# A change to a kernel

A Trainium2 kernel in raw Bass. Each change is traced through the code before it is run; then its result is given, and at the end why.

## The inputs

From the reference program:

~~~python
kernel_name = 'mk_prb_d2_jaxref_r8_a083d4'
~~~

The reference program's inputs, by name, type and shape:

~~~text
L0_attn_hidden_states: float32 [8, 256, 512]
L0_attn_Wqkv: float32 [512, 544]
L0_attn_Wo: float32 [512, 512]
L0_ffn_A: float32 [4, 16, 512]
L0_ffn_B: float32 [4, 512, 16]
L0_ffn_Wr: float32 [4, 512]
L1_attn_Wq: float32 [512, 16, 32]
L1_attn_bq: float32 [16, 32]
L1_attn_Wk: float32 [512, 16, 1]
L1_attn_bk: float32 [16, 1]
L1_attn_Wv: float32 [512, 16, 1]
L1_attn_bv: float32 [16, 1]
L1_ffn_gate_wq: int32 [1792, 512]
L1_ffn_gate_scale: float32 [1792]
L1_ffn_up_wq: int32 [1792, 512]
L1_ffn_up_scale: float32 [1792]
L1_ffn_down_wq: int32 [512, 1792]
L1_ffn_down_scale: float32 [512]
~~~

## The kernel

This version passes the check below. Parts that the changes do not touch are left out, as marked.

~~~python
import math
from contextlib import ExitStack
import numpy as np
import concourse.bass as bass
from concourse import mybir
P = 128
BATCH, SEQ, HID = 8, 256, 512
NH, HD = 32, 16
CHUNK = 512
NCH = BATCH * SEQ // CHUNK
NT = CHUNK // P
NK = HID // P
NB = CHUNK // SEQ
HG = 4
NHG = NH // HG
NE, LR = 4, 16
INTER = 1792
NI = INTER // P
EPS = 1e-5
SCALE = HD ** -0.5
LORA_SCALE = 16.0 / math.sqrt(16.0)
PART_Q = [0, 0, 1, 0, 2, 1]
PART_K = [0, 1, 0, 2, 0, 1]
R_ALIBI = 6 * HD
R_MAX = R_ALIBI + 6
ROWS = R_MAX + 3
TOKC = 2 * HD + NE + NE * LR
C_V, C_L, C_M = HD, 2 * HD, 2 * HD + NE
C1 = 3 * HD
VC = 3 * HD + 1
XS = 256.0
HS = 2.0 ** -17
TR = 4
NJ = SEQ // TR
JT = P // TR
XSLOTS = 6
PSLOTS = 6
F32, BF16, F16, I32 = mybir.dt.float32, mybir.dt.bfloat16, mybir.dt.float16, mybir.dt.int32
ALU = mybir.AluOpType
ACT = mybir.ActivationFunctionType
AX = mybir.AxisListType
def max_groups():
    out, j = [], 0
    while j < NJ:
        n = 8
        while j + n > NJ or n * TR * (j + n) > 512:
            n -= 1
        out.append((j, n))
        j += n
    return out
N_FFN = 2 * NK + 4
MAXG = max_groups()
NMG = len(MAXG)
COST = {"xT0": 1.05, "tok": 1.8, "kT": 0.25, "q": 3.5, "pv": 0.65, "attT": 0.5, "out": 4.4, "xT1": 0.95, "tok1": 1.15,
        "gate": 1.75, "up": 1.75, "half": 3.05, "down": 3.05}
def cost(step):
    if step[0] == "exp":
        return 0.22 if step[3] == 1 else 0.44
    if step[0] == "max":
        j0, count = MAXG[step[2]]
        return 0.06 + count * max(0.085, TR * (j0 + count) / 2400 + 0.015)
    return COST.get(step[0], 0.0)
def item(step, due=None, after=None, gap=0.0):
    return step, due, after, gap
class Order:
    def __init__(self):
        self.now, self.end, self.steps = 0.0, {}, []
    def put(self, step):
        start = self.now
        self.now += cost(step)
        self.end[step] = self.now
        self.steps.append((self.now, step))
    def ready(self, it):
        step, due, after, gap = it
        if after is None:
            return 0.0
        return self.end[after] + gap if after in self.end else math.inf
    def merge(self, timed, filler, ahead):
        timed, filler = [list(t) for t in timed], [list(f) for f in filler]
        open_half = None
        while any(timed) or any(filler):
            heads = [t for t in timed if t and (self.ready(t[0]) <= self.now)
                     and not (open_half and t[0][0][0] in ("xT1", "tok1"))]
            heads.sort(key=lambda t: t[0][1])
            fill = [f for f in filler if f and self.ready(f[0]) <= self.now
                    and not (open_half and f[0][0][0] in B_STEPS and f[0][0] != open_half)]
            if heads and heads[0][0][1] <= self.now:
                track = heads[0]
            elif fill:
                track = fill[0]
            elif heads and heads[0][0][1] <= self.now + ahead:
                track = heads[0]
            else:
                waits = [max(self.ready(t[0]), t[0][1] - ahead) for t in timed if t] + [self.ready(f[0]) for f in filler if f]
                assert min(waits) < math.inf, [t[0] for t in timed + filler if t]
                self.now = min(w for w in waits if w > self.now)
                continue
            step = track.pop(0)[0]
            self.put(step)
            if step[0] == "half":
                open_half = ("down",) + step[1:]
            if step == open_half:
                open_half = None
B_STEPS = ("xT1", "tok1", "gate", "up", "half", "down")
KEPT = 3
LAST = 2 * NCH - 1
def attention_track(i, t0, slot, tail=None):
    out = []
    for g in range(NHG):
        t = t0 + slot * g
        out += [item(("exp", i, g, 0), t, ("nm", i), 6.0 if g == 0 else 0.0), item(("exp", i, g, 1), t + 0.25 * slot)]
        if g:
            out += [item(("pv", i, g - 1), t + 0.45 * slot, ("exp", i, g - 1, 2), 4.0)]
        elif i:
            out += [item(("pv", i - 1, NHG - 1), t + 0.45 * slot, ("exp", i - 1, NHG - 1, 2), 4.0)]
        out += [item(("exp", i, g, 2), t + 0.65 * slot)]
    if i + 2 <= LAST:
        out += [item(("gather", i + 2), t0 + slot * NHG)]
    return out
def max_track(i, t0, t1):
    first = ("gather", i)
    total = sum(cost(("max", i, n)) for n in range(NMG))
    out, spent = [], 0.0
    for n in range(NMG):
        out += [item(("max", i, n), t0 + (t1 - t0) * spent / total, first if n == 0 else None, 12.0 if i > 1 else 0.0)]
        spent += cost(("max", i, n))
    return out + [item(("nm", i), t1)]
def query_track(c, t0, t1):
    steps = [(("x_load", c), ("mix", c - 1), 0.0)] + [(("ln0", c, t), ("x_load", c) if t == 0 else None, 2.5) for t in range(NT)]
    steps += [(("xn0", c, t), ("ln0", c, t), 2.0) for t in range(NT)]
    steps += [(("xT0", c, t), ("xn0", c, t), 1.2) for t in range(NT)]
    steps += [(("tok", c, 0), ("xT0", c, 1), 0.8), (("q", c, 0), ("xT0", c, 3), 0.8), (("tok", c, 1), None, 0.0),
              (("q", c, 1), None, 0.0), (("kT", c), ("tok", c, 1), 3.0), (("q", c, 2), None, 0.0), (("q", c, 3), None, 0.0)]
    total = sum(cost(s[0]) for s in steps)
    out, spent = [], 0.0
    for step, after, gap in steps:
        out.append(item(step, t0 + (t1 - t0) * spent / total, after, gap))
        spent += cost(step)
    return out
def tail_items(i):
    c, t0 = i // 2, 2 * (i % 2)
    out = [item(("attT", i, 0), None, ("pv", i, NHG - 1), 1.8), item(("attT", i, 1)), item(("attT", i, 2)),
           item(("out", i, 0), None, ("attT", i, 2), 0.9), item(("ln1", c, t0)), item(("out", i, 1)),
           item(("ln1", c, t0 + 1))]
    return out
def norm_items(i):
    c, t0 = i // 2, 2 * (i % 2)
    blocked = ("up", c - 1, NI - 1)
    out = []
    for t in (t0, t0 + 1):
        out += [item(("xn1", c, t), None, blocked if (c and t == 0) else ("ln1", c, t), 0.0 if c and t == 0 else 2.0)]
    out += [item(("xT1", c, t), None, ("xn1", c, t), 1.2) for t in (t0, t0 + 1)]
    return out + [item(("tok1", c, i % 2), None, ("xT1", c, t0 + 1), 2.0)]
def gate_up(c):
    out = []
    for n in range(NI):
        out += [item(("gate", c, n), None, ("xT1", c, 3) if n == 0 else None, 2.0), item(("up", c, n))]
        if n in (1, 2, 3, 4):
            out += [item(("att%d" % n, c))]
    return out
def down(c):
    out = []
    for t in range(NT):
        out += [item(("half", c, t), None, ("up", c, NI - 1) if t == 0 else None, 0.0), item(("down", c, t))]
    return out
def at_due(items, t0, t1):
    total = sum(cost(it[0]) for it in items) + 0.01
    out, spent = [], 0.0
    for step, due, after, gap in items:
        out.append(item(step, t0 + (t1 - t0) * spent / total, after, gap))
        spent += cost(step)
    return out
def schedule():
    o = Order()
    for s in [("start",), ("x_load", 0), ("consts",)]:
        o.put(s)
    o.now = 8.0
    for t in range(NT):
        o.put(("ln0", 0, t))
        o.now += 0.9
        if t:
            o.put(("xn0", 0, t - 1))
            o.now += 0.7
    o.put(("xn0", 0, NT - 1))
    o.put(("tables",))
    for s in [("xT0", 0, t) for t in range(NT)]:
        o.put(s)
    o.now += 1.0
    for s in [("tok", 0, 0), ("q", 0, 0), ("tok", 0, 1), ("q", 0, 1), ("mix", 0), ("kT", 0),
              ("q", 0, 2), ("store", 2), ("q", 0, 3), ("store", 3), ("gather", 0), ("gather", 1)]:
        o.put(s)
    t = o.now
    o.merge([max_track(0, t + 12.0, t + 25.0)], [query_track(1, t, t + 22.0)], 4.0)
    for c in range(NCH):
        t = o.now
        timed = []
        kept = down(c - 2)[-KEPT:] if c >= 2 else []
        chain = []
        load = [item(("x1_load", c, 0)), item(("x1_load", c, 1))]
        late = ([item(("x1_load", c, 2), None, ("down", c - 1, 0), 4.0), item(("x1_load", c, 3), None, ("down", c - 1, 1), 4.0)] if c else
                [item(("x1_load", c, 2)), item(("x1_load", c, 3))])
        if c:
            tail = tail_items(2 * c - 1)
            load[0] = item(load[0][0], None, kept[-1][0] if kept else None)
            chain += tail[:3] + [item(("mix", c))] + tail[3:] + norm_items(2 * c - 1) + load + gate_up(c - 1) + down(c - 1)[:-KEPT] + late
        else:
            chain += [item(("late_loads",), t + 1.0)] + [item(("ffn_load", n), t + 10.0 + 4.0 * n) for n in range(N_FFN)]
            timed_loads = [item(s[0], t + 20.0) for s in load + late] + [item(("setup",), t + 50.0)]
        query = query_track(c + 1, 0, 1) if c and c + 1 < NCH else []
        total = sum(cost(it[0]) for it in chain + kept + query)
        total += sum(cost(("exp", 0, 0, w)) for w in range(3)) * 2 * NHG + 2 * NHG * cost(("pv", 0, 0))
        total += sum(cost(("max", 0, n)) for n in range(NMG)) * (2 if c + 1 < NCH else 1)
        total += sum(cost(it[0]) for it in tail_items(0) + norm_items(0))
        total = max(total, 2 * NHG * 4.6)
        slot = total / (2 * NHG)
        half = total / 2
        timed += [attention_track(2 * c, t, slot) + attention_track(2 * c + 1, t + half, slot)]
        for b in range(NB):
            if 2 * c + b < LAST:
                timed += [max_track(2 * c + b + 1, t + half * b + 13.0, t + half * (b + 1) - 7.0)]
        if query:
            timed += [query_track(c + 1, t + 0.12 * total, t + 0.45 * total)]
        timed += [at_due(tail_items(2 * c), t + half + 0.7 * slot, t + half + 2.5 * slot)
                  + at_due(norm_items(2 * c), t + total - 3.5 * slot, t + total - 0.5 * slot)]
        if c:
            o.merge(timed, [chain, kept], 8.0)
        else:
            o.merge(timed + [chain, timed_loads], [], 0.5)
    c = NCH - 1
    i = LAST
    chain = [item(("pv", i, NHG - 1), None, ("exp", i, NHG - 1, 2), 3.0)] + tail_items(i) + norm_items(i) + gate_up(c) + down(c)
    o.merge([], [chain, down(c - 1)[-KEPT:]], 0.0)
    assert len(o.steps) == len(set(o.steps))
    return o.steps
TIMED = schedule()
STEPS = [step for _, step in TIMED]
LAG = {"ACT": {"store": 5.0, "gather": 5.5, "gate": 0.1, "up": 1.9, "mix": 1.0},
       "DVE": {"q": 1.0, "exp": 2.4, "gate": 1.1, "up": 0.2, "xT1": 0.9, "pv": 0.1, "att2": 0.5, "att3": 1.5, "tok": 0.1},
       "POOL": {"q": 2.0, "exp": 1.6, "up": 3.0, "ln0": 0.9, "ln1": 0.9},
       "SP": {"q": 5.0, "late_loads": 8.0, "nm": 3.0, "down": 2.0}, "PE": {}}
def order_of(engine):
    lag = LAG[engine]
    return [step for _, step in sorted(TIMED, key=lambda ts: ts[0] + lag.get(ts[1][0], 0.0))]
POOL_OF = {"xT0": "A", "tok": "A", "kT": "A", "q": "A", "pv": "A", "attT": "A", "out": "A",
           "xT1": "B", "tok1": "B", "gate": "B", "up": "B", "half": "B", "max": "M", "exp": "E"}
USE = {}
for _kind in "ABME":
    for _n, _s in enumerate([s for s in STEPS if POOL_OF.get(s[0]) == _kind]):
        USE[_s] = (_kind, _n)
def build(nc, x, wqkv, wo, lora_a, lora_b, wr, wq1, bq1, wk1, bk1, wv1, bv1,
          gate_w, gate_s, up_w, up_s, down_w, down_s, q_rows, k_cols, mask, ident_f, ident_b, tri, out):
    with ExitStack() as ctx:
        def sb(name, shape, dt):
            return ctx.enter_context(nc.sbuf_tensor(name, shape, dt))
        def sem(name):
            return ctx.enter_context(nc.semaphore(name))
        def bank(name):
            return ctx.enter_context(nc.psum_tensor(name, [P, 512], F32))
        identf = sb("identf", [P, P], F32)
        identb = sb("identb", [P, P], BF16)
        identp = sb("identp", [P, P], BF16)
        maskb = sb("maskb", [P, P], BF16)
        blk = sb("blk", [P, 8], F32)
        sel = sb("sel", [P, TR], F32)
        selb = sb("selb", [P, NH, TR], BF16)
        mwin = sb("mwin", [P, 8, 32], BF16)
        tri_sb = sb("tri_sb", [P, NE, NE], F32)
        wq_sb = sb("wq_sb", [P, NK, HID], F32)
        wtok = sb("wtok", [P, NK, TOKC], F32)
        wo_sb = sb("wo_sb", [P, NK + 1, HID], F32)
        w48 = sb("w48", [P, NK, 3, C1], BF16)
        bias48 = sb("bias48", [P, C1], F32)
        wgu = sb("wgu", [P, 2, NK, INTER], F16)
        wd = sb("wd", [P, NI, HID], F16)
        sg = sb("sg", [P, NI], F32)
        su = sb("su", [P, NI], F32)
        sgx = sb("sgx", [P, NI], F32)
        sux = sb("sux", [P, NI], F32)
        cmax = sb("cmax", [P, 4], F32)
        dsb = sb("dsb", [P, HID], F32)
        xa = sb("xa", [P, NT, HID], F32)
        xT = xa[:, :, :].rearrange("p t (k n) -> p t k n", k=NK)
        st0 = sb("st0", [P, NT, 6], F32)
        mv0 = sb("mv0", [P, NT, 2], F32)
        rs0 = sb("rs0", [P, NT], F32)
        mhalf = sb("mhalf", [P, NT], F32)
        qs = sb("qs", [P, 2, 3, CHUNK], BF16)
        rq = sb("rq", [P, CHUNK], F32)
        kc = sb("kc", [P, NT, ROWS], BF16)
        kres = sb("kres", [P, NT, HD], F32)
        kk = sb("kk", [ROWS, 2, CHUNK], BF16)
        vv = sb("vv", [P, 2, NT, VC], BF16)
        vres = sb("vres", [P, NT, HD], F32)
        qq = sb("qq", [ROWS, NB, NH, SEQ], BF16)
        mx = sb("mx", [P, NB, NJ], F32)
        nres = sb("nres", [P, NJ], F32)
        nmp = sb("nmp", [P, NB, 3, NJ], BF16)
        e32 = sb("e32", [P, 2, CHUNK], F32)
        probs = sb("probs", [P, PSLOTS, 2, CHUNK], F16)
        rden = sb("rden", [P, 2 * HG], F32)
        osum = sb("osum", [P, 2 * HG, HD], F32)
        attn = sb("attn", [P, 2, HID], F32)
        midz = sb("midz", [P, NT, P], F32)
        attnT = sb("attnT", [P, NK + 1, SEQ], F32)
        lm = sb("lm", [P, NT, NE + NE * LR], F32)
        gate = sb("gate", [P, NT, NE], F32)
        gsum = sb("gsum", [P, NT], F32)
        gmx = sb("gmx", [P, NT], F32)
        gex = sb("gex", [P, NT, NE], F32)
        gcmp = sb("gcmp", [P, NT, NE, NE], F32)
        geq = sb("geq", [P, NT, NE, NE], F32)
        grk = sb("grk", [P, NT, NE], F32)
        x1 = sb("x1", [P, XSLOTS, HID], F32)
        st1 = sb("st1", [P, NT, 6], F32)
        mv1 = sb("mv1", [P, NT, 2], F32)
        rs1 = sb("rs1", [P, NT], F32)
        xs = sb("xs", [P, NT, 2, NK, P], F16)
        xs_flat = xs[:, :, :, :, :].rearrange("p t a k n -> p (t a k n)")
        xn1 = [xs_flat[:, t * 2 * HID:(t + 1) * 2 * HID].bitcast(F32) for t in range(NT)]
        wq1_st = xs_flat.bitcast(F32).rearrange("p (k d h) -> p k d h", k=NK, h=NH)
        t48 = sb("t48", [P, NT, C1], F32)
        kext = sb("kext", [P, 2, NT], F32)
        o1 = sb("o1", [P, NT, HD], F32)
        hbuf = sb("hbuf", [P, 2, NI, CHUNK], F16)
        S = hbuf[:, 1, NI - 4:NI, :].rearrange("p i n -> p (i n)").bitcast(F32)\
            .rearrange("p (t d e) -> p t d e", t=NT, d=HD)
        ebuf = sb("ebuf", [P, 2, CHUNK], F32)
        hf = sb("hf", [P, 2, CHUNK], F32)
        w48f = ebuf[:, 0, 0:NK * C1].rearrange("p (k n) -> p k n", k=NK)
        sprod = ebuf[:, 1, 0:NI]
        spare = hbuf[:, :, NI - 5, :].bitcast(F32)
        m1 = spare[:, 1, 0:2 * NT * HD].rearrange("p (a t d) -> p a t d", a=2, t=NT)
        den1 = spare[:, 1, 2 * NT * HD:3 * NT * HD].rearrange("p (t d) -> p t d", t=NT)
        ytmp = hf[:, 0, :]
        bq_st = ytmp.rearrange("p (d h) -> p d h", h=NH)
        w48r = hf[:, 1, 0:NK * C1].rearrange("p (k n) -> p k n", k=NK)
        pos_nat = probs[0:3 * NH, 0, 0, 0:SEQ].bitcast(BF16)
        pos_perm = probs[0:3 * NH, 1, 0, 0:SEQ].bitcast(BF16)
        BANKS = {k: [bank(f"{k}_bank0"), bank(f"{k}_bank1")] for k in "ABME"}
        s_x = [sem(f"x_tile{t}_loaded") for t in range(NT)]
        s_id, s_wt, s_wq, s_const = sem("identity_loaded"), sem("wtok_loaded"), sem("wq_loaded"), sem("constants_loaded")
        s_tri, s_wo, s_w1 = sem("tri_loaded"), sem("wo_loaded"), sem("layer1_small_loaded")
        s_qrow, s_posin, s_pos, s_posq = sem("slope_rows"), sem("pos_loaded"), sem("pos_permuted"), sem("pos_rows_placed")
        s_init, s_ffn = sem("pool_constants_set"), sem("ffn_weights_loaded")
        s_tab = sem("mask_tables_ready")
        s_cmax, s_call, s_wprep = sem("scale_product_ready"), sem("scale_maximum_ready"), sem("layer1_operands_ready")
        s_var0, s_eps0, s_rs0, s_xn0 = sem("variance0"), sem("variance0_plus_eps"), sem("rstd0"), sem("xn0_ready")
        s_var1, s_eps1, s_rs1, s_xn1 = sem("variance1"), sem("variance1_plus_eps"), sem("rstd1"), sem("xn1_ready")
        FULL = {k: [sem(f"{k}_bank0_full"), sem(f"{k}_bank1_full")] for k in "ABME"}
        FREE = {k: [sem(f"{k}_bank0_used"), sem(f"{k}_bank1_used")] for k in "ABME"}
        s_qh, s_qm, s_qp = sem("q_high"), sem("q_middle"), sem("q_low")
        s_qd = [sem(f"q_tile{m}_in_dram") for m in range(NK)]
        s_gather = [sem(f"q_batch{b}_gathered") for b in range(NB)]
        s_kc = sem("k_columns_ready")
        s_gd, s_ge, s_gated = sem("gate_differences"), sem("gate_exp"), sem("lora_middle_gated")
        s_norm = sem("attention_normalised")
        s_nmp = sem("max_parts_ready")
        s_nmrow = [sem(f"max_rows_placed{b}") for b in range(NB)]
        s_lo01, s_lo2 = sem("probs_low_by_pool"), sem("probs_low_by_vector")
        s_x1 = [sem(f"x1_slot{n}_loaded") for n in range(XSLOTS)]
        s_xh = sem("xs_high_ready")
        s_o1, s_x1o = sem("attention1_ready"), sem("attention1_added")
        s_sd, s_se, s_att1 = sem("scores1_ready"), sem("scores1_exp"), sem("attention1_done")
        s_sig, s_hh, s_hl = sem("gate_tanh"), sem("h_high_ready"), sem("h_low_ready")
        s_y = sem("y_ready")
        s_out = [sem(f"y_slot{n}_stored") for n in range(XSLOTS)]
        d_v = sem("vector_chain")
        def at_least(eng, s, v):
            if v > 0:
                eng.wait_ge(s, v)
        def psum(*step):
            kind, n = USE[step]
            return BANKS[kind][n % 2]
        def full(*step):
            kind, n = USE[step]
            return FULL[kind][n % 2]
        def free(*step):
            kind, n = USE[step]
            return FREE[kind][n % 2]
        def wait_full(eng, *step):
            kind, n = USE[step]
            eng.wait_ge(FULL[kind][n % 2], n // 2 + 1)
        def wait_free(eng, *step):
            kind, n = USE[step]
            at_least(eng, FREE[kind][n % 2], n // 2)
        def wait_used(eng, *step):
            kind, n = USE[step]
            eng.wait_ge(FREE[kind][n % 2], n // 2 + 1)
        def run(engine, steps):
            for name, *args in order_of(engine):
                if name in steps:
                    steps[name](*args)
        x_v = x.rearrange("(c t p) h -> c p t h", p=P, t=NT)
        out_v = out.rearrange("(c t p) h -> c p t h", p=P, t=NT)
        q_dram = nc.dram_tensor("q_parts", [NH * HD, 3, NB, SEQ], BF16).ap()
        block = ctx.enter_context(nc.Block())
        kp = "(k p) n -> p k n"
        layer1_small = [(wq1_st, wq1.rearrange("(k p) d h -> p k d h", p=P)),
                        (bq_st, bq1.partition_broadcast(P)),
                        (bias48[:, HD:2 * HD], bk1.partition_broadcast(P)),
                        (bias48[:, 2 * HD:C1], bv1.partition_broadcast(P)),
                        (w48f[:, :, HD:2 * HD], wk1.rearrange(kp, p=P)),
                        (w48f[:, :, 2 * HD:C1], wv1.rearrange(kp, p=P)),
                        (sg[:, :], gate_s), (su[:, :], up_s), (dsb[:, :], down_s.partition_broadcast(P))]
        N_GATHER = len(PART_Q)
        def store_tile(eng, c, m):
            eng.wait_ge(s_qp, c * NK + m + 1)
            eng.dma_start(q_dram[m * P:(m + 1) * P, :, :, :],
                          qs[:, m % 2, :, :].rearrange("p a (b t) -> p a b t", b=NB)).then_inc(s_qd[m], 16)
        def gather_heads(eng, i, tiles, parts, g0):
            c, b = i // 2, i % 2
            for m in tiles:
                eng.wait_ge(s_qd[m], 16 * (c + 1))
            h0, h1 = 8 * tiles[0], 8 * (tiles[-1] + 1)
            for g, part in enumerate(parts, g0):
                eng.dma_start(qq[HD * g:HD * g + HD, b, h0:h1, :],
                              q_dram[h0 * HD:h1 * HD, part, b, :].rearrange("(h d) t -> d h t", d=HD))\
                   .then_inc(s_gather[b], 16)
        @block.sync
        def _(sp):
            def x_load(c):
                if c:
                    wait_full(sp, "q", c - 1, NK - 1)
                for t in range(NT):
                    sp.dma_start(xa[:, t, :], x_v[c][:, t, :]).then_inc(s_x[t], 16)
                    if c == 0 and t == 0:
                        sp.dma_start(identf[:, :], ident_f).then_inc(s_id, 16)
            def consts():
                sp.dma_start(kc[:, :, R_ALIBI:ROWS], k_cols).then_inc(s_const, 16)
                sp.dma_start(identb[:, :], ident_b).then_inc(s_const, 16)
                sp.dma_start(maskb[:, :], mask).then_inc(s_const, 16)
                sp.dma_start(pos_nat, q_rows[3:6, :, 0:SEQ].rearrange("a h t -> (a h) t")).then_inc(s_posin, 16)
                for b in range(NB):
                    sp.dma_start(qq[R_ALIBI:R_ALIBI + 3, b, :, :], q_rows[0:3, :, 0:SEQ]).then_inc(s_qrow, 16)
            def tables():
                sp.wait_ge(s_pos, 1)
                for b in range(NB):
                    for a in range(3):
                        sp.dma_start(qq[R_ALIBI + 3 + a:R_ALIBI + 4 + a, b, :, :],
                                     pos_perm[a * NH:(a + 1) * NH, :]).then_inc(s_posq, 16)
            def q(c, m):
                if c or m < 2:
                    store_tile(sp, c, m)
            def gather(i):
                c, b = i // 2, i % 2
                if i == 0:
                    gather_heads(sp, 0, (0, 1), PART_Q, 0)
                    gather_heads(sp, 0, (2, 3), PART_Q[0:3], 0)
                    return
                if c:
                    wait_full(sp, "exp", i - 2, NHG - 1, 2)
                gather_heads(sp, i, (0, 1, 2, 3), PART_Q, 0)
            def late_loads():
                sp.dma_start(wo_sb[:, 0:NK, :], wo.rearrange(kp, p=P)).then_inc(s_wo, 16)
                sp.dma_start(wo_sb[0:NE * LR, NK, :], lora_b).then_inc(s_wo, 16)
                for dst, src in layer1_small:
                    sp.dma_start(dst, src).then_inc(s_w1, 16)
            def nm(i):
                b = i % 2
                sp.wait_ge(s_nmp, i + 1)
                for part in range(3):
                    sp.dma_start(qq[R_MAX + part:R_MAX + part + 1, b, :, :].rearrange("o h (r j) -> o (h r) j", r=TR),
                                 nmp[:, b, part, :]).then_inc(s_nmrow[b], 16)
            def x1_load(c, t):
                T = NT * c + t
                at_least(sp, s_out[T % XSLOTS], 16 * (T // XSLOTS))
                sp.dma_start(x1[:, T % XSLOTS, :], x_v[c][:, t, :]).then_inc(s_x1[T % XSLOTS], 16)
            def down(c, t):
                T = NT * c + t
                sp.wait_ge(s_y, T + 1)
                sp.dma_start(out_v[c][:, t, :], x1[:, T % XSLOTS, :]).then_inc(s_out[T % XSLOTS], 16)
            run("SP", {"x_load": x_load, "consts": consts, "tables": tables, "q": q, "gather": gather,
                       "late_loads": late_loads, "nm": nm, "x1_load": x1_load, "down": down})
            for n in range(XSLOTS):
                sp.wait_ge(s_out[n], 16 * len(range(n, NT * NCH, XSLOTS)))
        @block.gpsimd
        def _(pool):
            def start():
                pool.memset(mhalf[:, :], -0.5).then_inc(s_init, 1)
                pool.memset(vv[:, :, :, 3 * HD:VC], 1.0).then_inc(s_init, 1)
                pool.wait_ge(s_init, 2)
                pool.memset(wo_sb[NE * LR:P, NK, :], 0.0).then_inc(s_init, 1)
                pool.wait_ge(s_init, 3)
                pool.memset(midz[:, :, NE * LR:P], 0.0).then_inc(s_init, 1)
                pool.wait_ge(s_init, 4)
            def ffn_load(n):
                k = n // 2
                if n < 2 * NK:
                    pool.dma_start(wgu[:, n % 2, k, :], (gate_w, up_w)[n % 2][k * P:(k + 1) * P, :]).then_inc(s_ffn, 16)
                else:
                    cols = slice((n - 2 * NK) * INTER, (n - 2 * NK + 1) * INTER)
                    pool.dma_start(wd[:, :, :].rearrange("p i n -> p (i n)")[:, cols], down_w[:, cols]).then_inc(s_ffn, 16)
            def rstd(n, t, s_var, mv, rs, s_eps, s_rs):
                pool.wait_ge(s_var, n + 1)
                pool.tensor_scalar(rs[:, t:t + 1], mv[:, t, 1:2], EPS, None, ALU.add).then_inc(s_eps, 1)
                pool.wait_ge(s_eps, n + 1)
                pool.tensor_tensor(rs[:, t:t + 1], rs[:, t:t + 1], mhalf[:, t:t + 1], ALU.pow).then_inc(s_rs, 1)
            def ln0(c, t):
                rstd(NT * c + t, t, s_var0, mv0, rs0, s_eps0, s_rs0)
            def ln1(c, t):
                rstd(NT * c + t, t, s_var1, mv1, rs1, s_eps1, s_rs1)
            def setup():
                pool.wait_ge(s_cmax, 1)
                pool.partition_all_reduce(cmax[:, 1:2], cmax[:, 0:1], P, bass.bass_isa.ReduceOp.max).then_inc(s_call, 1)
            def q(c, m):
                wait_used(pool, "q", c, m)
                pool.tensor_scalar(qs[:, m % 2, 1, :], rq[:, :], 1.0, None, ALU.mult).then_inc(s_qm, 1)
                pool.wait_ge(s_qm, c * NK + m + 1)
                pool.tensor_tensor(qs[:, m % 2, 2, :], rq[:, :], qs[:, m % 2, 1, :], ALU.subtract).then_inc(s_qp, 1)
            def exp(i, g, w):
                u = 3 * (i * NHG + g) + w
                if w < 2:
                    wait_used(pool, "exp", i, g, w)
                    pool.tensor_tensor(probs[:, u % PSLOTS, 1, :], e32[:, u % 2, :], probs[:, u % PSLOTS, 0, :],
                                       ALU.subtract).then_inc(s_lo01, 1)
            def att4(c):
                pool.wait_ge(s_o1, c + 1)
                for t in range(NT):
                    x1v = x1[:, (NT * c + t) % XSLOTS, :].rearrange("p (d h) -> p d h", h=NH)
                    pool.tensor_tensor(x1v, x1v, o1[:, t, :].unsqueeze(2).broadcast_to([P, HD, NH]),
                                       ALU.add).then_inc(s_x1o, 1)
            def up(c, i):
                pool.wait_ge(s_hh, c * NI + i + 1)
                pool.tensor_tensor(hbuf[:, 1, i, :], hf[:, i % 2, :], hbuf[:, 0, i, :], ALU.subtract).then_inc(s_hl, 1)
            run("POOL", {"start": start, "ffn_load": ffn_load, "ln0": ln0, "ln1": ln1, "setup": setup, "q": q, "exp": exp,
                         "att4": att4, "up": up})
        @block.scalar
        def _(act):
            def start():
                act.dma_start(wtok[:, :, 0:C_L], wqkv[:, HID:HID + 2 * HD].rearrange(kp, p=P)).then_inc(s_wt, 16)
                act.dma_start(wtok[:, :, C_L:C_M], wr.rearrange(kp, p=P)).then_inc(s_wt, 16)
                act.dma_start(wtok[:, :, C_M:TOKC], lora_a.rearrange(kp, p=P)).then_inc(s_wt, 16)
                act.dma_start(wq_sb[:, :, :], wqkv[:, 0:HID].rearrange(kp, p=P)).then_inc(s_wq, 16)
                act.dma_start(tri_sb[:, :, :], tri).then_inc(s_tri, 16)
            def store(m):
                store_tile(act, 0, m)
            def gather(i):
                if i == 0:
                    gather_heads(act, 0, (2, 3), PART_Q[3:6], 3)
            def xT0(c, t):
                wait_full(act, "xT0", c, t)
                act.activation(xa[:, t, :], psum("xT0", c, t)[:, :], ACT.Copy).then_inc(free("xT0", c, t), 1)
            def q(c, m):
                n = c * NK + m
                wait_full(act, "q", c, m)
                if n >= 2:
                    act.wait_ge(s_qd[(m - 2) % NK], 16 * ((n - 2) // NK + 1))
                act.activation(qs[:, m % 2, 0, :].rearrange("p (b r j) -> p b r j", b=NB, r=TR),
                               psum("q", c, m)[:, :].rearrange("p (b j r) -> p b r j", b=NB, r=TR), ACT.Copy,
                               scale=SCALE).then_inc(s_qh, 1)
            def kT(c):
                wait_full(act, "kT", c)
                act.activation(kk[:, c % 2, :], psum("kT", c)[0:ROWS, 0:NT * P // 2].bitcast(BF16), ACT.Copy)\
                   .then_inc(free("kT", c), 1)
            def mix(c):
                act.wait_ge(s_gd, c + 1)
                act.activation(gex[:, :, :], gex[:, :, :], ACT.Exp).then_inc(s_ge, 1)
            def exp(i, g, w):
                n = i * NHG + g
                u = 3 * n + w
                if n and w < 2:
                    act.wait_ge(s_lo01, 2 * n) if w == 0 else act.wait_ge(s_lo2, n)
                elif w == 2:
                    act.wait_ge(s_lo01, 2 * n + 1)
                if u >= PSLOTS:
                    last = (u - PSLOTS) // 3
                    wait_full(act, "pv", last // NHG, last % NHG)
                wait_full(act, "exp", i, g, w)
                act.activation(e32[:, u % 2, :], psum("exp", i, g, w)[:, :], ACT.Exp)
                act.activation(probs[:, u % PSLOTS, 0, :], psum("exp", i, g, w)[:, :], ACT.Exp)\
                   .then_inc(free("exp", i, g, w), 1)
            def attT(i, k):
                wait_full(act, "attT", i, k)
                if i:
                    wait_full(act, "out", i - 1, 1)
                if k < 2:
                    act.activation(attnT[:, 2 * k:2 * k + 2, :].rearrange("p k (t j r) -> p (k t) j r", t=2, r=TR),
                                   psum("attT", i, k)[:, :].rearrange("p (x r j) -> p x j r", x=4, r=TR),
                                   ACT.Copy).then_inc(free("attT", i, k), 1)
                else:
                    act.activation(attnT[:, NK, :], psum("attT", i, k)[:, 0:SEQ], ACT.Copy)\
                       .then_inc(free("attT", i, k), 1)
            def xT1(c, t):
                wait_full(act, "xT1", c, t)
                act.activation(xs[:, t, 0, :, :].rearrange("p k n -> p (k n)"), psum("xT1", c, t)[:, :], ACT.Copy,
                               scale=XS).then_inc(s_xh, 1)
            def att2(c):
                act.wait_ge(s_sd, c + 1)
                act.activation(S[:, :, :, :], S[:, :, :, :], ACT.Exp, scale=SCALE).then_inc(s_se, 1)
            def up(c, i):
                wait_used(act, "up", c, i)
                act.activation(hbuf[:, 0, i, :], hf[:, i % 2, :], ACT.Copy).then_inc(s_hh, 1)
            def gate_(c, i):
                if c == 0 and i == 0:
                    act.wait_ge(s_wprep, 1)
                wait_full(act, "gate", c, i)
                if i >= 2:
                    wait_used(act, "gate", c, i - 2)
                act.activation(ebuf[:, i % 2, :], psum("gate", c, i)[:, :], ACT.Tanh, scale=sgx[:, i:i + 1])\
                   .then_inc(s_sig, 1)
            run("ACT", {"start": start, "store": store, "gather": gather, "xT0": xT0, "q": q, "kT": kT, "mix": mix, "exp": exp, "attT": attT,
                        "xT1": xT1, "att2": att2, "gate": gate_, "up": up})
        @block.tensor
        def _(pe):
            def xT0(c, t):
                if c == 0 and t == 0:
                    pe.wait_ge(s_id, 16)
                pe.wait_ge(s_xn0, NT * c + t + 1)
                wait_free(pe, "xT0", c, t)
                for k in range(NK):
                    mm = pe.transpose(psum("xT0", c, t)[:, k * P:(k + 1) * P], xa[:, t, k * P:(k + 1) * P], identf[:, :])
                mm.then_inc(full("xT0", c, t), 1)
            def tok(c, w):
                if c == 0 and w == 0:
                    pe.wait_ge(s_wt, 48)
                wait_used(pe, "xT0", c, 2 * w + 1)
                wait_used(pe, "xT0", c, 2 * w)
                wait_free(pe, "tok", c, w)
                for t in (0, 1):
                    for k in range(NK):
                        mm = pe.matmul(psum("tok", c, w)[:, t * TOKC:(t + 1) * TOKC], xT[:, 2 * w + t, k, :],
                                       wtok[:, k, :], start=(k == 0), stop=(k == NK - 1))
                mm.then_inc(full("tok", c, w), 1)
            def kT(c):
                pe.wait_ge(s_kc, 2 * c + 2)
                if c == 0:
                    pe.wait_ge(s_const, 48)
                wait_free(pe, "kT", c)
                kb = psum("kT", c)[0:ROWS, 0:NT * P // 2].bitcast(BF16)
                for t in range(NT):
                    mm = pe.transpose(kb[:, t * P:(t + 1) * P], kc[:, t, :], identb[:, :])
                mm.then_inc(full("kT", c), 1)
            def q(c, m):
                if c == 0 and m == 0:
                    pe.wait_ge(s_wq, 16)
                    for t in range(NT):
                        wait_used(pe, "xT0", c, t)
                wait_free(pe, "q", c, m)
                for k in range(NK):
                    mm = pe.matmul(psum("q", c, m)[:, :].rearrange("p (t n) -> p t n", t=NT),
                                   wq_sb[:, k, m * P:(m + 1) * P], xT[:, :, k, :], start=(k == 0), stop=(k == NK - 1))
                mm.then_inc(full("q", c, m), 1)
            def max_(i, n):
# ... lines 644 to 649 left out
                if i == 0 and n == 0:
                    pe.wait_ge(s_tab, 2)
                    pe.wait_ge(s_qrow, 16 * NB)
                    pe.wait_ge(s_posq, 48 * NB)
                wait_free(pe, "max", i, n)
                acc = psum("max", i, n)[:, 0:count * width].rearrange("p (g k) -> p g k", g=count)
                pe.matmul(acc[:, :, TR * j0:width], selb[:, :, :].rearrange("p h r -> p (h r)"),
                          mwin[:, 0:count, 0:TR * count], start=True, stop=False, skip_group_check=True)
                for g in range(count):
                    mm = pe.matmul(acc[:, g, :],
                                   qq[0:R_MAX, b, :, :].rearrange("p h (r j) -> p (h r) j", r=TR)[:, :, j0 + g],
                                   kk[0:R_MAX, c % 2, b * SEQ:b * SEQ + width], start=False, stop=True,
                                   skip_group_check=True)
                mm.then_inc(full("max", i, n), 1)
            def exp(i, g, w):
# ... lines 665 to 674 left out
                pe.matmul(acc[:, :].rearrange("p (h r j) -> p h r j", h=HG, r=TR),
                          kk[0:ROWS, c % 2, b * SEQ + kt * P:b * SEQ + (kt + 1) * P],
                          qv[:, :, :, qt * JT:(qt + 1) * JT],
                          start=(kt != qt), stop=True).then_inc(full("exp", i, g, w), 1)
            def pv(i, g):
# ... lines 680 to 685 left out
                for j in range(HG):
                    for qt, pairs in ((0, [(0, 0)]), (1, [(1, 0), (2, 1)])):
                        for w, kt in pairs:
                            for part in (0, 1):
                                mm = pe.matmul(pvb[:, qt, j, :], probs[:, (3 * n + w) % PSLOTS, part, j * P:(j + 1) * P],
                                               vv[:, c % 2, 2 * b + kt, :], start=(kt == 0 and part == 0),
                                               stop=(kt == qt and part == 1))
                mm.then_inc(full("pv", i, g), 1)
            def attT(i, k):
# ... lines 695 to 708 left out
            def out_(i, t):
                if i == 0 and t == 0:
                    pe.wait_ge(s_wo, 32)
                if t == 0:
                    for k in range(3):
                        wait_used(pe, "attT", i, k)
                wait_free(pe, "out", i, t)
                for k in range(NK + 1):
                    mm = pe.matmul(psum("out", i, t)[:, :], attnT[:, k, t * P:(t + 1) * P], wo_sb[:, k, :],
                                   start=(k == 0), stop=(k == NK))
                mm.then_inc(full("out", i, t), 1)
            def xT1(c, t):
                pe.wait_ge(s_xn1, NT * c + t + 1)
                wait_free(pe, "xT1", c, t)
                for k in range(NK):
                    mm = pe.transpose(psum("xT1", c, t)[:, k * P:(k + 1) * P], xn1[t][:, k * P:(k + 1) * P],
                                      identf[:, :])
                mm.then_inc(full("xT1", c, t), 1)
            def tok1(c, w):
# ... lines 728 to 732 left out
                for t in (0, 1):
                    for k in range(NK):
                        for part in (0, 1):
                            mm = pe.matmul(psum("tok1", c, w)[:, t * 3 * C1:(t + 1) * 3 * C1],
                                           xs[:, 2 * w + t, part, k, :],
                                           w48[:, k, :, :].rearrange("p a n -> p (a n)"),
                                           start=(k == 0 and part == 0), stop=(k == NK - 1 and part == 1))
                mm.then_inc(full("tok1", c, w), 1)
            def gate_or_up(name, c, i, m):
                wait_free(pe, name, c, i)
                for k in range(NK):
                    for part in (0, 1):
                        mm = pe.matmul(psum(name, c, i)[:, :].rearrange("p (t n) -> p t n", t=NT),
                                       wgu[:, m, k, i * P:(i + 1) * P], xs[:, :, part, k, :],
                                       start=(k == 0 and part == 0), stop=(k == NK - 1 and part == 1))
                mm.then_inc(full(name, c, i), 1)
            def gate_(c, i):
                if i == 0:
                    for t in range(NT):
                        wait_used(pe, "xT1", c, t)
                    if c == 0:
                        pe.wait_ge(s_ffn, 16 * N_FFN)
                gate_or_up("gate", c, i, 0)
            def up(c, i):
                gate_or_up("up", c, i, 1)
            def down_tiles(c, t, tiles):
                for i in tiles:
                    if t == 0:
                        pe.wait_ge(s_hl, c * NI + i + 1)
                    for part in (0, 1):
                        mm = pe.matmul(psum("half", c, t)[:, :], hbuf[:, part, i, t * P:(t + 1) * P], wd[:, i, :],
                                       start=(i == 0 and part == 0), stop=(i == NI - 1 and part == 1))
                return mm
            def half(c, t):
                wait_free(pe, "half", c, t)
                down_tiles(c, t, range(NI // 2))
            def down(c, t):
                down_tiles(c, t, range(NI // 2, NI)).then_inc(full("half", c, t), 1)
# ... lines 771 to 773 left out
        def _(dve):
            linked = [0]
            def link(ins):
                linked[0] += 1
                ins.then_inc(d_v, 1)
                dve.wait_ge(d_v, linked[0])
            def tables():
                dve.wait_ge(s_const, 48)
                dve.tensor_copy(identp[:, :].rearrange("p (r j) -> p r j", r=TR),
                                identb[:, :].rearrange("p (j r) -> p r j", r=TR))
                dve.tensor_reduce(blk[:, :], identb[:, 0:32].rearrange("p (g r) -> p g r", r=TR), AX.X, ALU.add)
                link(dve.tensor_reduce(sel[:, :], identb[:, :].rearrange("p (j r) -> p r j", r=TR), AX.X, ALU.add))
                dve.tensor_copy(selb[:, :, :], sel[:, :].unsqueeze(1).broadcast_to([P, NH, TR])).then_inc(s_tab, 1)
                dve.tensor_tensor(mwin[:, :, :], maskb[:, 0:32].unsqueeze(1).broadcast_to([P, 8, 32]),
                                  blk[:, :].unsqueeze(2).broadcast_to([P, 8, 32]), ALU.mult).then_inc(s_tab, 1)
                dve.wait_ge(s_posin, 16)
                dve.tensor_copy(pos_perm.rearrange("p (r j) -> p r j", r=TR),
                                pos_nat.rearrange("p (j r) -> p r j", r=TR)).then_inc(s_pos, 1)
            def stats(t, n, xin, st, mv, s_var):
                link(dve.bn_stats(st[:, t, :], xin))
                dve.bn_aggr(mv[:, t, :], st[:, t, :]).then_inc(s_var, 1)
            def ln0(c, t):
                dve.wait_ge(s_x[t], 16 * (c + 1))
                stats(t, NT * c + t, xa[:, t, :], st0, mv0, s_var0)
            def xn0(c, t):
                dve.wait_ge(s_rs0, NT * c + t + 1)
                dve.tensor_scalar(xa[:, t, :], xa[:, t, :], mv0[:, t, 0:1], rs0[:, t:t + 1],
                                  ALU.subtract, ALU.mult).then_inc(s_xn0, 1)
            def ln1(c, t):
                wait_used(dve, "out", 2 * c + t // 2, t % 2)
                stats(t, NT * c + t, x1[:, (NT * c + t) % XSLOTS, :], st1, mv1, s_var1)
            def xn1_(c, t):
                dve.wait_ge(s_rs1, NT * c + t + 1)
                if c and t == 0:
                    wait_full(dve, "up", c - 1, NI - 1)
                dve.tensor_scalar(xn1[t], x1[:, (NT * c + t) % XSLOTS, :], mv1[:, t, 0:1], rs1[:, t:t + 1],
                                  ALU.subtract, ALU.mult).then_inc(s_xn1, 1)
# ... lines 811 to 833 left out
            def q(c, m):
                dve.wait_ge(s_qh, c * NK + m + 1)
                at_least(dve, s_qp, c * NK + m)
                for b in range(NB):
                    cols = slice(b * SEQ, (b + 1) * SEQ)
                    sub = dve.scalar_tensor_tensor(out=rq[:, cols].rearrange("p (r j) -> p r j", r=TR),
                                                   in0=psum("q", c, m)[:, cols].rearrange("p (j r) -> p r j", r=TR),
                                                   scalar=SCALE,
                                                   in1=qs[:, m % 2, 0, cols].rearrange("p (r j) -> p r j", r=TR),
                                                   op0=ALU.mult, op1=ALU.subtract)
                sub.then_inc(free("q", c, m), 1)
# ... lines 845 to 894 left out
            def max_(i, n):
                j0, count = MAXG[n]
                width = TR * (j0 + count)
                wait_full(dve, "max", i, n)
                dve.tensor_reduce(mx[:, i % 2, j0:j0 + count],
                                  psum("max", i, n)[:, 0:count * width].rearrange("p (g k) -> p g k", g=count), AX.X,
                                  ALU.max).then_inc(free("max", i, n), 1)
            def nm(i):
                c, b = i // 2, i % 2
                for n in (NMG - 2, NMG - 1):
                    wait_used(dve, "max", i, n)
                at_least(dve, s_nmrow[b], 48 * c)
                mv = mx[:, b, :]
                link(dve.tensor_scalar(nmp[:, b, 0, :], mv, -1.0, None, ALU.mult))
                link(dve.scalar_tensor_tensor(out=nres[:, :], in0=mv, scalar=-1.0, in1=nmp[:, b, 0, :],
                                              op0=ALU.mult, op1=ALU.subtract))
                link(dve.tensor_copy(nmp[:, b, 1, :], nres[:, :]))
                dve.tensor_tensor(nmp[:, b, 2, :], nres[:, :], nmp[:, b, 1, :], ALU.subtract).then_inc(s_nmp, 1)
            def exp(i, g, w):
                if w < 2:
                    return
                n = i * NHG + g
                u = 3 * n + 2
                wait_used(dve, "exp", i, g, 2)
                dve.tensor_tensor(probs[:, u % PSLOTS, 1, :], e32[:, u % 2, :], probs[:, u % PSLOTS, 0, :],
                                  ALU.subtract).then_inc(s_lo2, 1)
            def pv(i, g):
# ... lines 922 to 929 left out
                if i and g == 0:
                    wait_full(dve, "attT", i - 1, 0)
                    wait_full(dve, "attT", i - 1, 1)
                h0 = HG * g * HD
                dve.tensor_tensor(attn[:, :, h0:h0 + HG * HD].rearrange("p t (h d) -> p t h d", d=HD),
                                  osum[:, :, :].rearrange("p (t h) d -> p t h d", t=2),
                                  rden[:, :].rearrange("p (t h) -> p t h", t=2).unsqueeze(3)
                                  .broadcast_to([P, 2, HG, HD]), ALU.mult).then_inc(s_norm, 1)
            def out_(i, t):
                T = 2 * i + t
                dve.wait_ge(s_x1[T % XSLOTS], 16 * (T // XSLOTS + 1))
                wait_full(dve, "out", i, t)
                dve.tensor_tensor(x1[:, T % XSLOTS, :], psum("out", i, t)[:, :], x1[:, T % XSLOTS, :],
                                  ALU.add).then_inc(free("out", i, t), 1)
            def xT1(c, t):
                dve.wait_ge(s_xh, NT * c + t + 1)
                dve.scalar_tensor_tensor(out=xs[:, t, 1, :, :].rearrange("p k n -> p (k n)"),
                                         in0=psum("xT1", c, t)[:, :], scalar=XS,
                                         in1=xs[:, t, 0, :, :].rearrange("p k n -> p (k n)"), op0=ALU.mult,
                                         op1=ALU.subtract).then_inc(free("xT1", c, t), 1)
            def tok1(c, w):
                wait_full(dve, "tok1", c, w)
                dve.tensor_reduce(t48[:, 2 * w:2 * w + 2, :],
                                  psum("tok1", c, w)[:, 0:6 * C1].rearrange("p (t a n) -> p t n a", t=2, a=3),
                                  AX.X, ALU.add).then_inc(free("tok1", c, w), 1)
                if w == 1:
                    wait_used(dve, "tok1", c, 0)
                    wait_used(dve, "tok1", c, 1)
                    link(dve.scalar_tensor_tensor(out=t48[:, :, :], in0=t48[:, :, :], scalar=1.0 / XS,
                                                  in1=bias48[:, :].unsqueeze(1).broadcast_to([P, NT, C1]),
                                                  op0=ALU.mult, op1=ALU.add))
            def att1(c):
                q, k = t48[:, :, 0:HD], t48[:, :, HD:2 * HD]
                whole = [P, NT, HD, HD]
                s4 = S[:, :, :, :]
                dve.tensor_reduce(kext[:, 0, :], k, AX.X, ALU.max)
                link(dve.tensor_reduce(kext[:, 1, :], k, AX.X, ALU.min))
                dve.tensor_tensor(m1[:, 0, :, :], q, kext[:, 0, :].unsqueeze(2).broadcast_to([P, NT, HD]), ALU.mult)
                link(dve.tensor_tensor(m1[:, 1, :, :], q, kext[:, 1, :].unsqueeze(2).broadcast_to([P, NT, HD]),
                                       ALU.mult))
                dve.tensor_tensor(m1[:, 0, :, :], m1[:, 0, :, :], m1[:, 1, :, :], ALU.max)
                link(dve.tensor_tensor(s4, q.unsqueeze(3).broadcast_to(whole), k.unsqueeze(2).broadcast_to(whole),
                                       ALU.mult))
            def att2(c):
                whole = [P, NT, HD, HD]
                s4 = S[:, :, :, :]
                dve.tensor_tensor(s4, s4, m1[:, 0, :, :].unsqueeze(3).broadcast_to(whole), ALU.subtract)\
                   .then_inc(s_sd, 1)
            def att3(c):
                v = t48[:, :, 2 * HD:C1]
                s4 = S[:, :, :, :]
                dve.wait_ge(s_se, c + 1)
                link(dve.tensor_reduce(den1[:, :, :], s4, AX.X, ALU.add))
                link(dve.tensor_tensor(s4, s4, v.unsqueeze(2).broadcast_to([P, NT, HD, HD]), ALU.mult))
            def att4(c):
                dve.tensor_reduce(o1[:, :, :], S[:, :, :, :], AX.X, ALU.add).then_inc(s_att1, 1)
                link(dve.reciprocal(den1[:, :, :], den1[:, :, :]))
                dve.wait_ge(s_att1, c + 1)
                dve.tensor_tensor(o1[:, :, :], o1[:, :, :], den1[:, :, :], ALU.mult).then_inc(s_o1, 1)
            def gate_(c, i):
                dve.wait_ge(s_sig, c * NI + i + 1)
                if i >= 2:
                    dve.wait_ge(s_hl, c * NI + i - 1)
                dve.scalar_tensor_tensor(out=hf[:, i % 2, :], in0=ebuf[:, i % 2, :], scalar=1.0,
                                         in1=psum("gate", c, i)[:, :], op0=ALU.add,
                                         op1=ALU.mult).then_inc(free("gate", c, i), 1)
            def up(c, i):
                wait_used(dve, "gate", c, i)
                wait_full(dve, "up", c, i)
                dve.scalar_tensor_tensor(out=hf[:, i % 2, :], in0=psum("up", c, i)[:, :], scalar=sux[:, i:i + 1],
                                         in1=hf[:, i % 2, :], op0=ALU.mult, op1=ALU.mult)\
                   .then_inc(free("up", c, i), 1)
            def down(c, t):
                T = NT * c + t
                wait_full(dve, "half", c, t)
                if t == 0:
                    dve.wait_ge(s_hl, (c + 1) * NI)
                dve.wait_ge(s_x1o, T + 1)
                at_least(dve, s_y, T)
                dve.tensor_tensor(ytmp, psum("half", c, t)[:, :], dsb[:, :], ALU.mult).then_inc(free("half", c, t), 1)
                wait_used(dve, "half", c, t)
                dve.tensor_tensor(x1[:, T % XSLOTS, :], x1[:, T % XSLOTS, :], ytmp, ALU.add).then_inc(s_y, 1)
# ... lines 1012 to 1014 left out
def _parts(a, n=3):
    out, rest = [], np.asarray(a, np.float64)
    for _ in range(n):
        p = rest.astype(np.dtype("bfloat16"))
        out.append(p)
        rest = rest - p.astype(np.float64)
    return np.stack(out)
def _constants():
    bf = np.dtype("bfloat16")
    base = 2.0 ** (-2.0 ** (-(math.log2(NH) - 3)))
    slopes = (base ** np.arange(1, NH + 1, dtype=np.float64)).astype(np.float32).astype(np.float64)
    pos = np.arange(SEQ, dtype=np.float64)
    q_rows = np.zeros((6, NH, CHUNK), bf)
    q_rows[0:3] = _parts(slopes)[:, :, None]
    q_rows[3:6] = np.tile(_parts(-slopes[:, None] * pos[None, :]), (1, 1, NB))
    k_cols = np.ones((P, NT, ROWS - R_ALIBI), bf)
    for t in range(NT):
        k_cols[:, t, 0:3] = ((t % (SEQ // P)) * P + np.arange(P))[:, None]
    i = np.arange(P)
    return {
# ... lines 1035 to 1038 left out
        "tri": np.tile(np.tril(np.ones((NE, NE), np.float32), -1)[None], (P, 1, 1)),
    }
def kernel(**inputs):
# ... lines 1042 to 1044 left out
    laid = {
        "x": a["L0_attn_hidden_states"].reshape(BATCH * SEQ, HID),
        "wqkv": a["L0_attn_Wqkv"], "wo": a["L0_attn_Wo"],
        "lora_a": a["L0_ffn_A"].reshape(NE * LR, HID).T,
# ... lines 1049 to 1061 left out
    for name, v in laid.items():
        v = np.ascontiguousarray(v)
        arrays[f"in_{name}"] = v
        args.append(nc.dram_tensor(f"in_{name}", v.shape, mybir.dt.from_np(v.dtype), kind="ExternalInput").ap())
    args.append(nc.dram_tensor("out_y", (BATCH * SEQ, HID), F32, kind="ExternalOutput").ap())
    build(nc, *args)
    r = _run(nc, [arrays], core_ids=[0])
    return r.results[0]["out_y"].reshape(BATCH, SEQ, HID)
~~~

## The check

Each version is built for the chip and then run in the instruction-level simulator with its race detector on. The run must end, and the outputs must be finite and agree with the reference within bounds. A version can fail by a data race, a semaphore race, a deadlock, NaN or inf, wrong values, a read of memory that it has not written, or a refusal by the build. The simulator fills memory that was never written with NaN and refuses most reads of bytes that still belong to an earlier tile.

## Change 1, to the kernel above

~~~diff
--- before.py
+++ after.py
@@ -187,10 +187,11 @@
         o.put(s)
     o.now += 1.0
     for s in [("tok", 0, 0), ("q", 0, 0), ("tok", 0, 1), ("q", 0, 1), ("mix", 0), ("kT", 0),
-              ("q", 0, 2), ("store", 2), ("q", 0, 3), ("store", 3), ("gather", 0), ("gather", 1)]:
+              ("q", 0, 2), ("store", 2), ("q", 0, 3), ("store", 3), ("gather", 0)]:
         o.put(s)
     t = o.now
-    o.merge([max_track(0, t + 12.0, t + 25.0)], [query_track(1, t, t + 22.0)], 4.0)
+    o.merge([max_track(0, t + 12.0, t + 26.0), query_track(1, t + 14.0, t + 34.0)[1:],
+             [item(("x_load", 1), t), item(("gather", 1), t + 1.0)]], [], 0.0)
     for c in range(NCH):
         t = o.now
         timed = []
~~~

### Trace

1. The diff has two hunks, both inside `schedule()`.
   - Hunk a drops `("gather", 1)` from the fixed list after `("store", 3)`.
   - Hunk b replaces a merge of `max_track(0)` with a query filler. It now has three timed tracks, no filler and `ahead` 0: `max_track(0, t+12, t+26)`, `query_track(1, t+14, t+34)[1:]`, and `x_load(1)` at t followed by `gather(1)` at t+1.
   - No instruction body changes. What moves is the order on SP, PE and DVE and the bank parity in `USE`. The buffers concerned are `xa`, `q_dram`, `qq[.., b=1]`, `qs` and the A and M banks.

2. Is a step lost or duplicated? `query_track` begins with `("x_load", c)`, and `[1:]` removes exactly that. The new list restores it, along with `gather(1)`, so each appears once and `assert len(o.steps) == len(set(o.steps))` holds.

3. Can the merge stall?
   - At now=t, `x_load(1)` is due and has no `after`. The next wait is t+1, for `gather(1)`.
   - The next is t+12, for `max(0,0)`, whose `after` is `gather(0)`.
   - `ln0(1,*)` are due at t+14, since zero-cost steps add nothing to `spent`. Their `x_load` is in `end`.
   - `xn0` follows 2.0 later and `xT0` another 1.2 later. A head that is not ready has a finite time greater than now, so `min(waits) < math.inf` holds.
   - Max work is about 7 and query work 22.05, so the merge ends near t+40. `nm(0)` falls near t+26.

4. Does SP order put a wait before its producer?
   - The SP store for `q(0,1)` sorts at its end plus 5.0. `gather(0)` sits 0.25+3.5+3.5 = 7.25 after that end, so it comes later.
   - Then come `x_load(1)` at t and `gather(1)` at t+1. `x_load(1)` waits on `wait_full(sp, "q", c - 1, NK - 1)`, which PE raises. `gather(1)` waits for 16 on each `s_qd[m]`, reached by SP's two stores and ACT's two. Closed.

5. Does `x_load(1)` overwrite `xa` too early? The full count of `q(0,3)` comes after all chunk-0 PE reads of `xT`. TensorE matmuls complete in program order, as the Trainium skill's TensorE page states. The DVE and ACT writes precede those reads through `s_xn0` and the `xT0` used counts.

6. Could a chunk-1 store overwrite `q_dram` before `gather(1)` has read it?
   - `store_tile(sp, 1, m)` sorts at the end of `q(1,m)` plus 5, far after t+1, on the same SP queue.
   - The Trainium skill's DMA page says that, within one queue of one engine, a later completion implies the earlier read is finished, but that nothing orders the 16 engines. So queue position alone is not a full proof.
   - What stands between them: `gather(1)` issues near t+1, and the store needs load, norm, transpose, `q` and `s_qp`. The earlier order likewise had no printed wait on `s_gather[1]` before that store. The separation is now larger; a small doubt remains.
   - ACT's part of `gather(0)` reads tiles 2 and 3. PE now runs `max(0,0)` before every `q(1,m)`; its gather wait is among left-out lines.

7. Is there a cycle through SP `nm(0)` and the stores?
   - ACT `q(1,2)` has n=6 and waits for `s_qd[0]` to reach 32, that is, store(1,0).
   - SP runs `nm(0)` first only if nm+3 < q10+5.
   - A cycle also needs DVE to place `nm(0)` after `q(1,2)`, so nm > q12+1. Since q12 ≥ q10+7, that gives nm > q10+8, a contradiction.
   - `q(1,3)` with store(1,1) needs nm < q11+2 and nm > q13+1, again impossible.

8. Do the A banks still drain? The order is xT0 ×4, tok0, q0, tok1, q1, kT, q2, q3. So q2 reuses q1's bank and q3 reuses kT's. Neither needs `q(1,2)` evacuated. M banks are separate, and DVE's `max` sorts at PE's time, so reduces follow their matmuls.

9. Does starting loop 0 right after `q(1,3)` cross orders?
   - If `q(1,3)` ends at t', POOL puts it at t'+2.0. `exp(0,0,0)` costs 0.44 and sorts at about t'+2.04.
   - Even swapped, POOL's `exp` depends on ACT and PE `exp`, and none of the printed lines makes those wait on POOL `q(1,3)`. PE `exp` waits are partly left out.
   - `nm(0)` is more than 6 earlier, and its SP step precedes store(1,3). Then `gather(2)` waits for 32 on `s_qd`, long after those stores.

10. Do single-buffered statistics suffer? `ln0(1,t)` rewrites `mv0` after `xn0(0,t)` on DVE, and POOL's `rs0` write follows `s_var0`. DVE's `s_x[t]` wait of 32 guards the read of the new `xa`. Closed.

11. Nothing found fails. The change delays the chunk-1 query work and puts max first. The riskiest access is store(1,0) into `q_dram` against the later-issued `gather(1)`, held by SP order and the long chain to `eng.wait_ge(s_qp, c * NK + m + 1)`. The deadlock candidate is excluded by step 7. The forecast is a pass.

Verdict before the run: it passes the check (chance of passing: 88 in 100).

### Result

The version failed with a data race.

~~~text
RaceCondition: Single-core race (core 0)
WRITE(q_parts) without proper synchronization with prior op READ(q_parts) that updates q_batch1_gathered to 64, but this WRITE only waited on q_batch1_gathered >= 0. Both are SDMA packets (numbered per (queue, engine) ring, over the whole run, in the order their producers registered them): prior is packets on HWDGE queue of SP (qSPDynamicHW) engines 0,1,2,3,4,5,6,7,8,9,10,11,12,13,14,15 (#35 on engine 0); current is packets on HWDGE queue of SP (qSPDynamicHW) engines 0,1,2,3,4,5,6,7,8,9,10,11,12,13,14,15 (#38 on engine 0): the two DMAs spray these bytes over their engines differently (or the s [cut]
Prior Instruction I-99 :  SP DMACopy out=[dt.bfloat16@qq_set+794624:[[16384, 16], [256, 32], [1, 256]]] in=[dt.bfloat16@q_parts_set+256:[[1536, 16], [24576, 32], [1, 256]]] queue=qSPDynamicHW mode=Copy oob_is_err=True cce_op=AluOpType.bypass single_packet=False ant_dge_precooked=True  update:S[q_batch1_gathered]+=16
Current Instruction I-103 :  SP DMACopy wait:S[q_low]>=5 out=[dt.bfloat16@q_parts_set:[[1536, 128], [1, 1536]]] in=[dt.bfloat16@qs_set:[[3072, 128], [1, 1536]]] queue=qSPDynamicHW mode=Copy oob_is_err=True cce_op=AluOpType.bypass single_packet=False ant_dge_precooked=True  update:S[q_tile0_in_dram]+=16
~~~

## Trying a fix

Step 6 names the pair but misses what protected it. I-99 is gather(1)'s fourth copy (4 × 16 = 64) reading `q_parts`; I-103 is store(1,0), waiting only for `s_qp` >= 1·4+0+1 = 5. The message is cut after "differently". Before the change SP issued `gather(1)`, then `x_load(1)`. On each ring a later write follows an earlier read, so all 16 counts of `s_x` proved the gather's reads finished, and `ln0`, `xT0`, `q` and `s_qp` carried that to the store. Hunk b puts `x_load` at t, `gather` at t+1, cutting this chain. A repair can order the store after those reads; swapping the two items restores it without another wait. In later chunks `gather(3)` and `gather(5)` already precede `x_load(2)` and `x_load(3)`.

~~~diff
--- before.py
+++ after.py
@@ -192,5 +192,5 @@
     t = o.now
     o.merge([max_track(0, t + 12.0, t + 26.0), query_track(1, t + 14.0, t + 34.0)[1:],
-             [item(("x_load", 1), t), item(("gather", 1), t + 1.0)]], [], 0.0)
+             [item(("gather", 1), t), item(("x_load", 1), t + 1.0)]], [], 0.0)
     for c in range(NCH):
         t = o.now
~~~

Both DMAs use all 16 SP rings, so the loads' completion again covers every gather read before store(1,0). `x_load(1)` now queues behind the gather's `s_qd` waits, but the chunk-0 stores need nothing from it, and `ln0(1,0)` is due only at t+14, so no cycle appears. Step counts and space stay unchanged. The remaining risk is a second fault from running max before the queries, likely small because the semaphore counts follow `USE`. Chance of passing: 90 in 100.

The patched version passed the check.

The run confirms that gathering before loading restores the missing order; the patched version was not run on a chip. The patch cures the fault and adds no wait. It gives up one part of the change, the early issue of `x_load(1)`, and keeps max ahead of the queries. Protection still rests on issue order in `schedule()`; a wait in `store_tile` on `s_gather[1]` for the earlier chunks' copies, untested, would state it directly.

## Why change 1 failed

Within one ring a later packet's write comes after an earlier packet's read, but across engines nothing is ordered; the Trainium skill's DMA page has the same rule. Before the change a load issued behind the gather carried that order to the store through its completion semaphore, since no printed line makes the store wait for the gather itself. A chip has the same unordered pair; whether it corrupts data there was not run.

The trace in hindsight. Step 6 went wrong. It found the exact pair and cited the exact rule, then closed on elapsed time: "The separation is now larger; a small doubt remains." It also claimed "The earlier order likewise had no printed wait on `s_gather[1]` before that store", treating the old order as equally unprotected. No direct wait existed, but an indirect one did.

Step 4 had already written down the new order, "`x_load(1)` at t and `gather(1)` at t+1", without asking what the old order had guaranteed. Walking back from `eng.wait_ge(s_qp, c * NK + m + 1)` through `s_xn0` to `s_x[t]` would have ended at a load issued ahead of the gather. The patched version differs from the failing one in that order alone.

Step 11 repeated the error by resting on "SP order and the long chain". Step 1 counted two hunks where the diff has one. It also listed the bank parity in `USE` as moving, but in this merge the A steps come only from the query track and the M steps only from the max track, each in its old order, so their numbers stay. Step 3's "`nm(0)` falls near t+26" took a due time for a scheduled time: the merge picks the earliest due step, and the query steps due before t+26 run first, so `nm(0)` lands near t+37 and the merge ends near t+44, not t+40; the failure does not turn on it.

To carry over. When a change moves a DMA past another on one queue, check whether the other's completion semaphore was what proved the moved DMA's reads finished before a later overwrite. Estimated time between issue points proves no order.
